# A change to a kernel

A Trainium2 kernel in raw Bass. Each change is traced through the code before it is run; then its result is given, and at the end why.

## The inputs

From the reference program:

~~~python
kernel_name = 'mk_prb_d1_jaxref_r8_e23d6b'
~~~

The reference program's inputs, by name, type and shape:

~~~text
L0_attn_x: float32 [16, 256, 128]
L0_attn_w_q: float32 [128, 128]
L0_attn_s_q: float32 []
L0_attn_b_q: float32 [128]
L0_attn_w_k: float32 [128, 128]
L0_attn_s_k: float32 []
L0_attn_b_k: float32 [128]
L0_attn_w_v: float32 [128, 128]
L0_attn_s_v: float32 []
L0_attn_b_v: float32 [128]
L0_attn_w_o: float32 [128, 128]
L0_attn_s_o: float32 []
L0_attn_b_o: float32 [128]
L0_ffn_k0: bool [256, 512]
L0_ffn_k1: bool [512, 512]
L0_ffn_k2: bool [512, 128]
L0_ffn_s0: float32 []
L0_ffn_s1: float32 []
L0_ffn_s2: float32 []
~~~

## The kernel

This version passes the check below. Parts that the changes do not touch are left out, as marked.

~~~python
import itertools
from contextlib import ExitStack
import concourse.bass as bass
from concourse import mybir
BATCH, SEQ, HID = 16, 256, 128
HEADS, DH = 16, 8
HALF = HEADS // 2
FEAT = 512
P = 128
TT = SEQ // P
FB = FEAT // P
PARTS = 2
ROWS = DH * PARTS * PARTS
MROWS = ROWS + PARTS
TILE = P // 2
COLS = HALF * SEQ
QUARTER = HALF // 2
HROWS = PARTS * QUARTER * TT
GROUP = 4
GROUPS = HEADS // GROUP
VC = 32
# ... lines 22 to 28 left out
K_UP = 2.0 ** 14
SCORE_UP = 2.0 ** 28
# ... lines 31 to 36 stand in the diff
        "l0b": 1, "qk": 1, "l1b": 1,
        "max1": 2, "l2": 2, "v": 2, "xT": 2, "l1a": 2}
class Step:
    def __init__(self, first):
        self.first = first
    def has(self, lag):
        return 0 <= self.first - lag < BATCH
    def batch(self, lag):
        return self.first - lag
    def par(self, lag):
        return self.batch(lag) % 2
    def third(self, lag):
        return self.batch(lag) % 3
    def wait(self, eng, sem, per_batch, lag, k):
        v = per_batch * self.batch(lag) + k
        if v > 0:
            eng.wait_ge(sem, v)
    def wait_dma(self, eng, sems, lag, later=1):
# ... lines 55 to 62 stand in the diff
    ALU, ACT, AX = mybir.AluOpType, mybir.ActivationFunctionType, mybir.AxisListType
    q_scratch = nc.dram_tensor("q_scratch", (2 * DH, PARTS, HALF, SEQ), f16, kind="Internal").ap()
    k_scratch = nc.dram_tensor("k_scratch", (2 * DH, PARTS, HALF, SEQ), f16, kind="Internal").ap()
    with ExitStack() as ctx:
        def sb(name, shape, dt):
            return ctx.enter_context(nc.sbuf_tensor(name, shape, dt))
        def sem(name):
            return ctx.enter_context(nc.semaphore(name))
        w_sb = sb("w_sb", [P, 4, HID], f32)
        bqkv_sb = sb("bqkv_sb", [P, 3], f32)
        bo_sb = sb("bo_sb", [P, 1, HID], f32)
        sc_sb = sb("sc_sb", [P, 7], f32)
# ... lines 75 to 81 left out
        sc_down = sb("sc_down", [P, 3], f32)
        sgn = sb("sgn", [P, 8], f32)
        ffn_scale = sb("ffn_scale", [P, 1], f32)
        ident = sb("ident", [P, P], f32)
# ... lines 86 to 95 left out
        exp_scale = sb("exp_scale", [P, 1], f32)
# ... lines 97 to 105 left out
        xres = [sb(f"xres{n}", [P, TT, HID], f32) for n in range(2)]
        xT = [sb(f"xT{n}", [P, SEQ], f32) for n in range(2)]
# ... lines 108 to 113 left out
        neg_max = sb("neg_max", [P, 2, 2, QUARTER, TT], f32)
# ... lines 115 to 117 left out
        v_ext = [sb(f"v_ext{n}", [P, TT, HEADS, VC], f32) for n in range(2)]
        r0_hi = sb("r0_hi", [P, FB, SEQ], f16)
        r0_lo = sb("r0_lo", [P, FB, SEQ], f16)
        r1_hi = sb("r1_hi", [P, FB, SEQ], f16)
        r1_lo = sb("r1_lo", [P, FB, SEQ], f16)
        ffn = [sb(f"ffn{n}", [P, TT, HID], f32) for n in range(2)]
# ... lines 124 to 126 left out
        probs = [sb(f"probs{n}", [P, GROUP, TT, SEQ], f32) for n in range(GROUPS)]
        turned = sb("turned", [P, GROUPS, SEQ // TURN, VC], f32)
        rden = sb("rden", [P, GROUPS, SEQ // TURN], f32)
        ctxn = sb("ctxn", [P, SEQ // TURN, GROUPS, DH], f32)
        ctx_back = sb("ctx_back", [P, SEQ], f32)
        ctxT = sb("ctxT", [P, SEQ], f32)
        outs = [sb(f"outs{n}", [P, TT, HID], f32) for n in range(2)]
        def bank(name, count=1):
            return ctx.enter_context(nc.psum_tensor(name, [P, count * 2 * SEQ], f32))
# ... lines 136 to 146 stand in the diff
        bo_loaded = sem("bo_loaded")
        ffn_weights_loaded = sem("ffn_weights_loaded")
        x_loaded = [sem(f"x_loaded{n}") for n in range(2)]
        hi_stored = sem("hi_stored")
        lo_stored = sem("lo_stored")
        rows_loaded = sem("rows_loaded")
        max_rows_loaded = [sem(f"max_rows_loaded{n}") for n in range(2)]
        out_stored = [sem(f"out_stored{n}") for n in range(2)]
# ... lines 155 to 179 left out
        xres_ready = sem("xres_ready")
# ... lines 181 to 187 left out
        s_psum = sem("s_psum")
        max_ready = sem("max_ready")
        max_hi_ready = sem("max_hi_ready")
        max_parts_ready = sem("max_parts_ready")
        max_part_zeroed = sem("max_part_zeroed")
        maxT_psum = sem("maxT_psum")
        max_rows_ready = sem("max_rows_ready")
        v_psum = sem("v_psum")
        v_ready = sem("v_ready")
# ... lines 197 to 199 left out
        l1_psum = sem("l1_psum")
        r1_hi_ready = sem("r1_hi_ready")
        r1_ready = sem("r1_ready")
        l2_psum = sem("l2_psum")
        ffn_ready = sem("ffn_ready")
        y_ready = sem("y_ready")
# ... lines 206 to 213 stand in the diff
        o_psum = sem("o_psum")
        out_ready = sem("out_ready")
        N_ATTN_DMAS = 3
        N_FFN_DMAS = 3
# ... lines 218 to 223 stand in the diff
            engine.tensor_tensor(xT_lo[s.par(lag)][:, :], xT[s.par(lag)][:, :], xT_hi[s.par(lag)][:, :],
                                 ALU.subtract).then_inc(xT_split, 1)
        def split_qk(s, engine, eng, lag):
            s.wait(eng, hi_ready, 1, lag, 1)
            s.wait(eng, lo_stored, 16 * 2, lag + 1, 16 * 2)
            engine.tensor_tensor(qk_part[:, 1, :, :], qk[:, :, :], qk_part[:, 0, :, :], ALU.subtract
                                 ).then_inc(lo_ready, 1)
        def store_q(s, eng, part, ready, stored):
            s.wait(eng, ready, 1, -1, 1)
            eng.dma_start(q_scratch[:, part], qk_part[:, part, 0, :]).then_inc(stored, 16)
        def load_q_rows(s, eng, lag):
            s.wait(eng, hi_stored, 32, lag, 32)
            s.wait(eng, lo_stored, 32, lag, 32)
            for par in range(2):
                q_src = q_scratch[par * DH:(par + 1) * DH].rearrange("d (a x) e t -> (d a) x (e t)", x=1)
                eng.dma_start(q_rows[s.third(lag)][par * TILE:par * TILE + ROWS, :],
                              q_src.to_broadcast([DH * PARTS, PARTS, COLS])).then_inc(rows_loaded, 16)
        @block.sync
        def _(sp):
# ... lines 243 to 294 left out
            def load_k_rows(s, b, stored):
                s.wait(sp, stored, 32, -1, 32)
                for par in range(2):
                    first = par * TILE + b
                    k_src = k_scratch[par * DH:(par + 1) * DH, b:b + 1].rearrange("d x e t -> d x (e t)")
                    sp.dma_start(k_rows[s.third(-1)][first:first + ROWS - b:PARTS, :],
                                 k_src.to_broadcast([DH, PARTS, COLS])).then_inc(rows_loaded, 16)
            def store_max(s, lag, half):
                for par in range(2):
                    sp.dma_start(q_rows[s.third(lag)][par * TILE + ROWS:par * TILE + MROWS,
                                                    half * COLS // 2:(half + 1) * COLS // 2],
                                 max_rows[half][par * HROWS:(par + 1) * HROWS, :]).then_inc(max_rows_loaded[half], 16)
            def load_weights():
                u32 = mybir.dt.uint32
                for dst, src, loaded in (
                        (w_sb[:, :, :], w4, attn_weights_loaded),
                        (sc_sb[:, :], sc7.to_broadcast([P, 7]), attn_weights_loaded),
                        (bqkv_sb[:, :], bqkv, attn_weights_loaded),
                        (k0_sb[:, :, :].bitcast(u32), k0.rearrange("(a p) f -> p a f", p=P), ffn_weights_loaded),
                        (k1_sb[:, :, :].bitcast(u32), k1.rearrange("(a p) f -> p a f", p=P), ffn_weights_loaded),
# ... lines 315 to 321 stand in the diff
        def _(pool):
            def step(s):
                if s.has(0) and s.first != 0:
# ... lines 325 to 347 left out
                if s.first == -1:
                    for n in range(2):
                        nc.gpsimd.memset(max_part[n][:, :], 0.0).then_inc(max_part_zeroed, 1)
                    for n in range(2):
                        nc.gpsimd.memset(v_ext[n][:, :, :, :], 0.0).then_inc(v_zeroed, 1)
                    pool.wait_ge(v_zeroed, 2)
                    pool.wait_ge(max_part_zeroed, 2)
# ... lines 355 to 377 stand in the diff
                s.wait(pool, max_ready, HALF, lag, QUARTER * (half + 1))
                s.wait(pool, maxT_psum, 2, lag + 1, half + 1)
                nc.gpsimd.tensor_scalar(max_down[:, :, :], full.rearrange("p x h t -> p x (h t)"), 1.0 / MAX_UP, None,
                                        ALU.mult).then_inc(max_hi_ready, 1)
                nc.gpsimd.tensor_scalar(part[:, :, 0].rearrange("p x h t -> p x (h t)"),
                                        full.rearrange("p x h t -> p x (h t)"), 1.0 / MAX_UP, None, ALU.mult
                                        ).then_inc(max_hi_ready, 1)
                s.wait(pool, max_hi_ready, 4, lag, 2 * half + 2)
                nc.gpsimd.tensor_tensor(part[:, :, 1].rearrange("p x h t -> p x (h t)"), max_down[:, :, :],
                                        part[:, :, 0].rearrange("p x h t -> p x (h t)"), ALU.subtract
                                        ).then_inc(max_parts_ready, 1)
            def residual(s):
# ... lines 390 to 392 left out
                s.wait(pool, y_ready, 1, 2, 1)
                nc.gpsimd.tensor_tensor(xres[s.par(0)][:, :, :], xin[s.par(0)][:, :, :],
                                        bo_sb[:, :, :].to_broadcast([P, TT, HID]), ALU.add
                                        ).then_inc(xres_ready, 1)
# ... lines 397 to 399 left out
            nc.gpsimd.memset(ident[:, :], 0.0).then_inc(ident_zeroed, 1)
            nc.gpsimd.memset(ident16[:, :], 0.0).then_inc(ident_zeroed, 1)
            pool.wait_ge(ident_zeroed, 2)
            for m in (ident, ident16):
                nc.gpsimd.affine_select(out=m[:, :], in_=m[:, :], compare_op=ALU.not_equal, fill=1.0, base=0,
                                        pattern=[[-1, P]], channel_multiplier=1).then_inc(ident_ready, 1)
# ... lines 406 to 412 stand in the diff
                nc.scalar.activation(dst[:, 2 * k:2 * k + 2, :].rearrange("p m t -> p (m t)"), b[:, :],
                                     ACT.Relu).then_inc(ready, 1)
            def step(s):
                for j in range(HALF):
                    if s.has(2):
# ... lines 418 to 433 stand in the diff
                        relu_hi(0, psum("l0a"), r0_hi, r0_hi_ready)
# ... lines 435 to 445 stand in the diff
                    if j == 4 and s.has(-1):
                        s.wait(act, xT_psum, 1, -1, 1)
                        s.wait(act, v_psum, 1, 1, 1)
                        s.wait(act, l0_psum, 2, 1, 2)
                        for dst in (xT, xT_hi):
                            nc.scalar.activation(dst[s.par(-1)][:, :], psum("xT")[:, TT * HID:], ACT.Copy, scale=X_UP
                                                 ).then_inc(xT_copied, 1)
# ... lines 453 to 473 stand in the diff
                        s.wait(act, qk_psum, 1, -1, 1)
                        s.wait(act, lo_ready, 1, 0, 1)
                        for n in range(2):
                            nc.scalar.activation(qk[:, n, :], psum("qk")[:, n * SEQ:(n + 1) * SEQ], ACT.Identity,
                                                 scale=rows_scale[:, n:n + 1], bias=rows_bias[:, n:n + 1]
# ... lines 479 to 484 left out
                    if j == 7 and s.has(0):
                        s.wait(act, l1_psum, 2, 0, 1)
                        s.wait(act, l2_psum, 1, 1, 1)
                        relu_hi(0, psum("l1a"), r1_hi, r1_hi_ready)
            def second_layer_weights(half):
                act.wait_ge(signs_ready, 1)
                act.wait_ge(ffn_weights_loaded, 16 * N_FFN_DMAS)
                blocks = slice(half * FB // 2, (half + 1) * FB // 2)
# ... lines 493 to 509 stand in the diff
                s.wait_dma(dve, x_loaded, -1)
                for t in range(TT):
                    nc.vector.bn_stats(stats[:, t, :], xin[s.par(-1)][:, t, :]).then_inc(ln_step, 1)
            def relu_lo(k, b, hi, lo, ready):
                nc.vector.scalar_tensor_tensor(
                    out=lo[:, 2 * k:2 * k + 2, :].rearrange("p m t -> p (m t)"), in0=b[:, :], scalar=0.0,
                    in1=hi[:, 2 * k:2 * k + 2, :].rearrange("p m t -> p (m t)"),
                    op0=ALU.max, op1=ALU.subtract).then_inc(ready, 1)
            def step(s):
                if s.first == -1:
# ... lines 520 to 523 left out
                    for tt in range(TT):
                        last = nc.vector.tensor_scalar(xn[:, tt, :], xin[0][:, tt, :], meanvar[:, tt, 0:1],
                                                       rstd[:, tt:tt + 1], ALU.subtract, ALU.mult)
                    last.then_inc(xn_ready, 1)
# ... lines 528 to 531 left out
                for j in range(HALF):
                    if s.has(1):
# ... lines 534 to 542 stand in the diff
                        s.wait(dve, r1_hi_ready, 2, 1, 2)
                        s.wait(dve, l2_psum, 1, 2, 1)
                        relu_lo(1, psum("l1b"), r1_hi, r1_lo, r1_ready)
                    if j == 1 and s.has(-1) and s.first != -1:
                        moments(s)
# ... lines 548 to 565 stand in the diff
                    if j == 4 and s.first == 0:
                        third_layer_weights()
# ... lines 568 to 580 stand in the diff
                        s.wait(dve, lo_ready, 1, 0, 1)
                        nc.vector.tensor_copy(qk_part[:, 0, :, :], qk[:, :, :]).then_inc(hi_ready, 1)
                    if j == 7 and s.first == -1:
                        split_qk(s, nc.vector, dve, -1)
                    if j == 7 and s.has(0):
                        s.wait(dve, r1_hi_ready, 2, 0, 1)
                        s.wait(dve, l2_psum, 1, 1, 1)
                        relu_lo(0, psum("l1a"), r1_hi, r1_lo, r1_ready)
            def moments(s):
                s.wait(dve, xn_ready, 1, 0, 1)
                s.wait(dve, ln_step, TT, -1, TT)
                for tt in range(TT):
# ... lines 593 to 601 stand in the diff
                nc.vector.tensor_scalar(sc_down[:, :], sc_sb[:, 0:3], 1.0 / X_UP, None, ALU.mult
# ... lines 603 to 610 left out
                nc.vector.tensor_scalar(sgn[:, 6:7], sgn[:, 1:2], -W1_DOWN, None, ALU.mult).then_inc(signs_ready, 1)
                nc.vector.tensor_tensor(sgn[:, 2:4], sgn[:, 0:2], s01, ALU.mult).then_inc(setup_step, 1)
            def first_layer_weights():
# ... lines 614 to 617 left out
                nc.vector.tensor_scalar(w0[:, :], w0d[:, :], sgn[:, 4:5], None, ALU.mult).then_inc(w0_ready, 1)
            def row_scales():
# ... lines 620 to 652 left out
                nc.vector.reciprocal(most_qk[:, :], score_up[:, :]).then_inc(bound_step, 1)
                dve.wait_ge(bound_step, 11)
                nc.vector.tensor_tensor(up[:, 0:1], up[:, 0:1], most_qk[:, :], ALU.mult).then_inc(bound_step, 1)
# ... lines 656 to 660 left out
            def third_layer_weights():
                nc.vector.scalar_tensor_tensor(out=ffn_scale[:, :], in0=sgn[:, 2:3], scalar=FFN_SCALE,
                                               in1=sgn[:, 3:4], op0=ALU.mult, op1=ALU.mult).then_inc(setup_step, 1)
                nc.vector.tensor_scalar(w2[:, :, :], k2_sb[:, :, :], 2.0, -1.0, ALU.mult, ALU.add)
# ... lines 665 to 671 stand in the diff
            USERS = [("max1", 2, max_rows_ready, 2, 2), ("l0a", 0, r0_ready, 2, 1), ("l2", 1, ffn_ready, 1, 1),
                     ("l0b", 0, r0_ready, 2, 2), ("v", 1, v_ready, 1, 1), ("xT", -1, xT_copied, 2, 2),
                     ("max0", 1, max_rows_ready, 2, 1), ("qk", -1, qk_scaled, 2, 2), ("o", 3, out_ready, 1, 1),
                     ("l1a", 0, r1_ready, 2, 1), ("l1b", 0, r1_ready, 2, 2)]
            def take_bank(s, name):
                users = [u for u in USERS if WORK[u[0]] == WORK[name]]
                at = [u[0] for u in users].index(name)
                for back in range(1, len(users) + 1):
                    _, lag, done, per_batch, k = users[(at - back) % len(users)]
                    lag += 1 if back > at else 0
                    if s.has(lag):
                        s.wait(pe, done, per_batch, lag, k)
                        break
                return psum(name)
            def rows_of(rows, n, head, lines):
# ... lines 687 to 702 stand in the diff
                        c = (TT * par + kt) * SEQ
                        last = mm(dst[:, c:c + SEQ], k[:, kt * P:(kt + 1) * P], q, start=True, stop=True)
                last.then_inc(st_psum, 1)
            def scores_for_max(s, j):
                if j == 0:
# ... lines 708 to 714 stand in the diff
                        c = (TT * par + qt) * SEQ
                        last = mm(dst[:, c:c + SEQ], q[:, qt * P:(qt + 1) * P], k, start=True, stop=True)
                last.then_inc(s_psum, 1)
            def context(s, lag, half):
                s.wait(pe, probs_ready, HALF, lag, QUARTER * (half + 1))
# ... lines 720 to 735 stand in the diff
                    c = (2 * k + m) * P
                    for n, part in enumerate((xT_hi, xT_lo)):
                        last = mm(b[:, m * SEQ:(m + 1) * SEQ], w0[:, c:c + P], part[s.par(0)][:, :],
                                  start=n == 0, stop=n == 1)
                last.then_inc(l0_psum, 1)
            def layer1_block(b, m):
                for kk in range(FB):
                    for n, part in enumerate((r0_hi, r0_lo)):
                        last = mm(b[:, (m % 2) * SEQ:(m % 2 + 1) * SEQ], w1[:, kk, m * P:(m + 1) * P],
                                  part[:, kk, :], start=kk == n == 0, stop=kk == FB - 1 and n == 1)
                return last
            def layer2_tile(b, t):
                for kk in range(FB):
                    for n, part in enumerate((r1_hi, r1_lo)):
# ... lines 750 to 758 stand in the diff
                        pe.wait_ge(ones_loaded, 96)
                    if s.has(1):
                        scores_for_max(s, j)
# ... lines 762 to 768 stand in the diff
                        if s.first == 0:
                            pe.wait_ge(w0_ready, 1)
                        s.wait(pe, xT_split, 1, 0, 1)
                        layer0(s, 0, take_bank(s, "l0a"))
# ... lines 773 to 790 stand in the diff
                        for tt in range(TT):
                            c = (TT + tt) * P
                            last = nc.tensor.transpose(b[:, c:c + P], xn[:, tt, :], ident[:, :])
                        last.then_inc(xT_psum, 1)
                    if j == 3 and s.first == -1:
                        pe.wait_ge(most_ready, 1)
                        mm(work[0][:, 2:3], ones_f32[:, :], most_qk[:, :], start=True, stop=True
                           ).then_inc(most_psum, 1)
                        keep_warm(WARM_QK)
# ... lines 800 to 806 stand in the diff
                        for n in range(2):
                            last = mm(b[:, n * SEQ:(n + 1) * SEQ], w_sb[:, n, :], xT[s.par(-1)][:, :],
# ... lines 809 to 820 stand in the diff
                        s.wait(pe, r0_ready, 2, 0, 2)
                        if s.has(1):
                            s.wait(pe, v_ready, 1, 1, 1)
                        layer1_block(take_bank(s, "l1a"), 0)
                    if j == 7 and s.has(0):
                        layer1_block(psum("l1a"), 1).then_inc(l1_psum, 1)
# ... lines 827 to 837 left out
            pe.wait_ge(ones_ready, 3)
# ... lines 839 to 845 stand in the diff
    import numpy as np
# ... lines 847 to 856 left out
    arrays = {
        "x": np.asarray(L0_attn_x),
        "w4": w4,
        "bqkv": np.stack([by_parity_dim_head(L0_attn_b_q), by_parity_dim_head(L0_attn_b_k), by_tile_group(L0_attn_b_v)],
                         axis=1),
# ... lines 862 to 876 left out
~~~

## The check

Each version is built for the chip and then run in the instruction-level simulator with its race detector on. The run must end, and the outputs must be finite and agree with the reference within bounds. A version can fail by a data race, a semaphore race, a deadlock, NaN or inf, wrong values, a read of memory that it has not written, or a refusal by the build. The simulator fills memory that was never written with NaN and refuses most reads of bytes that still belong to an earlier tile.

## Change 1, to the kernel above

~~~diff
--- before.py
+++ after.py
@@ -31,6 +31,7 @@
 MAX_UP = 2.0 ** 14
 FFN_SCALE = 2.0 * 2.0 * 2.0 / (X_UP * W0_DOWN * W1_DOWN)
 FIRST_STEP, LAST_STEP = -2, BATCH + 3
+LAST_STEADY = BATCH - 1
 WARM_START, WARM_QK, WARM_ROWS = 16, 6, 4
 TURN = 32
 WORK = {"l0a": 0, "max0": 0, "o": 0,
@@ -55,8 +56,8 @@
         v = 16 * (self.batch(lag) // 2 + later)
         if v > 0:
             eng.wait_ge(sems[self.par(lag)], v)
-def run_steps(eng, step):
-    for i in range(FIRST_STEP, LAST_STEP + 1):
+def run_steps(step, last):
+    for i in range(FIRST_STEP, last + 1):
         step(Step(i))
 def build(nc, x, w4, bqkv, bo, sc7, k0, k1, k2, out):
     f32, bf16, f16, u8 = mybir.dt.float32, mybir.dt.bfloat16, mybir.dt.float16, mybir.dt.uint8
@@ -136,11 +137,14 @@
         s_pair = bank("s_pair", 2)
         st_pair = bank("st_pair", 2)
         ctx_bank = bank("ctx_bank")
-        work = [bank(f"work{n}") for n in range(3)]
+        work_pair = bank("work_pair", 2)
+        work = [work_pair[:, 0:2 * SEQ], work_pair[:, 2 * SEQ:], bank("work2")]
         def max_pairs(b):
             return [st_pair, s_pair] if b == 0 else [s_pair]
-        def exp_pairs(b):
-            return [st_pair, s_pair] if b == BATCH - 1 else [st_pair]
+        def last_max_pair(j):
+            return [s_pair, st_pair, s_pair, st_pair, work_pair, s_pair, st_pair, work_pair][j]
+        def last_exp_pair(n):
+            return st_pair if n == 0 else [s_pair, st_pair, work_pair][(n - 1) % 3]
         def psum(name):
             return work[WORK[name]]
         attn_weights_loaded = sem("attn_weights_loaded")
@@ -206,8 +210,11 @@
         st_psum = sem("st_psum")
         probs_ready = sem("probs_ready")
         ctx_psum = sem("ctx_psum")
+        last_ctx_psum = sem("last_ctx_psum")
         ctx_turned = sem("ctx_turned")
         rden_ready = sem("rden_ready")
+        last_rden_ready = sem("last_rden_ready")
+        last_ctxn_ready = sem("last_ctxn_ready")
         ctxn_ready = sem("ctxn_ready")
         ctx_back_ready = sem("ctx_back_ready")
         ctxT_ready = sem("ctxT_ready")
@@ -218,6 +225,8 @@
         LOADS = 16 * 8
         MAX_LOADS = 16 * 2
         block = ctx.enter_context(nc.Block())
+        def wait_group(s, eng, lag, g):
+            eng.wait_ge(last_ctx_psum, (3 - lag) * GROUPS + g - 1)
         def split_xT(s, engine, eng, lag):
             s.wait(eng, xT_copied, 2, lag, 2)
             s.wait(eng, l0_psum, 2, lag + 2, 2)
@@ -315,7 +324,7 @@
                         (k2_sb[:, :, :].bitcast(u32), k2.rearrange("(a p) f -> p a f", p=P), ffn_weights_loaded),
                         (bo_sb[:, 0, :], bo.to_broadcast([P, HID]), bo_loaded)):
                     sp.dma_start(dst, src).then_inc(loaded, 16)
-            run_steps(sp, step)
+            run_steps(step, LAST_STEP)
             for n in range(2):
                 sp.wait_ge(out_stored[n], 16 * BATCH // 2)
         @block.gpsimd
@@ -355,23 +364,39 @@
                     for n in range(2):
                         nc.gpsimd.memset(v_ext[n][:, :, :, DH:DH + 1], 1.0).then_inc(v_ones_ready, 1)
                 if s.has(2):
-                    s.wait(pool, ffn_ready, 1, 2, 1)
-                    s.wait(pool, xres_ready, 1, 2, 1)
-                    s.wait(pool, out_ready, 1, 4, 1)
-                    nc.gpsimd.tensor_tensor(y[s.par(2)][:, :, :], ffn[s.par(2)][:, :, :], xres[s.par(2)][:, :, :],
-                                            ALU.add).then_inc(y_ready, 1)
+                    add_ffn(s, 2)
                 if s.has(0):
                     residual(s)
                 if s.has(3):
-                    s.wait(pool, rden_ready, 1, 3, 1)
                     s.wait(pool, ctx_turned, 2, 3, 2)
-                    s.wait(pool, ctx_back_ready, 1, 4, 1)
-                    nc.gpsimd.tensor_tensor(
-                        ctxn[:, :, :, :].rearrange("p b g d -> p g b d"), turned[:, :, :, 0:DH],
-                        rden[:, :, :].unsqueeze(3).to_broadcast([P, GROUPS, SEQ // TURN, DH]), ALU.mult
-                        ).then_inc(ctxn_ready, 1)
+                    normalise(s, 3, GROUPS)
                 if s.has(1):
                     split_max(s, 1, 0)
+            def drain(s):
+                add_ffn(s, 2)
+                split_max(s, 2, 1)
+                split_max(s, 1, 0)
+                split_max(s, 1, 1)
+                s.wait(pool, ctx_turned, 2, 3, 2)
+                normalise(s, 3, GROUPS)
+                s.wait(pool, ctx_turned, 2, 2, 2)
+                normalise(s, 2, GROUPS)
+                add_ffn(s, 1)
+                s.wait(pool, ctx_turned, 2, 1, 2)
+                normalise(s, 1, GROUPS - 1)
+            def add_ffn(s, lag):
+                s.wait(pool, ffn_ready, 1, lag, 1)
+                s.wait(pool, xres_ready, 1, lag, 1)
+                s.wait(pool, out_ready, 1, lag + 2, 1)
+                nc.gpsimd.tensor_tensor(y[s.par(lag)][:, :, :], ffn[s.par(lag)][:, :, :], xres[s.par(lag)][:, :, :],
+                                        ALU.add).then_inc(y_ready, 1)
+            def normalise(s, lag, groups):
+                s.wait(pool, rden_ready, 1, lag, 1)
+                s.wait(pool, ctx_back_ready, 1, lag + 1, 1)
+                nc.gpsimd.tensor_tensor(
+                    ctxn[:, :, 0:groups, :].rearrange("p b g d -> p g b d"), turned[:, 0:groups, :, 0:DH],
+                    rden[:, 0:groups, :].unsqueeze(3).to_broadcast([P, groups, SEQ // TURN, DH]), ALU.mult
+                    ).then_inc(ctxn_ready, 1)
             def split_max(s, lag, half):
                 full = neg_max[:, half]
                 part = max_part[half][:, 0:2 * HROWS].rearrange("p (x r h t) -> p x r h t", x=2, r=PARTS, h=QUARTER)
@@ -406,7 +431,8 @@
             nc.gpsimd.memset(ones[:, :], MAX_UP).then_inc(ones_ready, 1)
             nc.gpsimd.memset(zeros[:, :], 0.0).then_inc(ones_ready, 1)
             nc.gpsimd.memset(ones_f32[:, :], 1.0).then_inc(ones_ready, 1)
-            run_steps(pool, step)
+            run_steps(step, LAST_STEADY)
+            drain(Step(BATCH))
         @block.scalar
         def _(act):
             def relu_hi(k, b, dst, ready):
@@ -418,16 +444,13 @@
                         s.wait(act, st_psum, HALF, 2, j + 1)
                         if j % QUARTER == 0:
                             s.wait(act, ctx_psum, 2, 3, j // QUARTER + 1)
-                        pairs = exp_pairs(s.batch(2))
-                        nc.scalar.activation(
-                            probs[j // 2][:, j % 2 * 2:j % 2 * 2 + 2, :, :].rearrange("p h k q -> p (h k q)"),
-                            pairs[j % len(pairs)][:, :], ACT.Exp, scale=exp_scale[:, :]).then_inc(probs_ready, 1)
+                        exps(j, st_pair)
                     if j == 0 and s.has(1):
                         s.wait(act, l1_psum, 2, 1, 2)
                         s.wait(act, l2_psum, 1, 2, 1)
                         relu_hi(1, psum("l1b"), r1_hi, r1_hi_ready)
                     if j == 0 and s.has(2):
-                        copy_max(s, 2, 1)
+                        copy_max(s, 2, 1, psum("max1"))
                     if j == 2 and s.has(0):
                         s.wait(act, l1_psum, 2, 1, 2)
                         s.wait(act, l0_psum, 2, 0, 1)
@@ -435,11 +458,7 @@
                     if j == 2 and s.has(1):
                         if s.first == 1:
                             act.wait_ge(w2_ready, 1)
-                        s.wait(act, l2_psum, 1, 1, 1)
-                        s.wait(act, y_ready, 1, 3, 1)
-                        nc.scalar.activation(ffn[s.par(1)][:, :, :].rearrange("p t c -> p (t c)"),
-                                             psum("l2")[:, 0:TT * HID], ACT.Copy, scale=ffn_scale[:, :]
-                                             ).then_inc(ffn_ready, 1)
+                        ffn_out(s)
                     if j == 3 and s.has(0):
                         s.wait(act, l0_psum, 2, 0, 2)
                         relu_hi(1, psum("l0b"), r0_hi, r0_hi_ready)
@@ -453,21 +472,14 @@
                     if j == 4 and s.first == 0:
                         load_q_rows(s, act, 0)
                     if j == 4 and s.has(1):
-                        s.wait(act, v_psum, 1, 1, 1)
                         s.wait(act, ctx_psum, 2, 3, 2)
                         if s.first == 1:
                             act.wait_ge(v_ones_ready, 2)
-                        nc.scalar.activation(
-                            v_ext[s.par(1)][:, :, :, 0:DH],
-                            psum("v")[:, 0:TT * HID].rearrange("p (t h d) -> p t h d", t=TT, d=DH), ACT.Copy
-                        ).then_inc(v_ready, 1)
+                        values(s)
                     if j == 4 and s.has(3):
-                        s.wait(act, ctx_back_ready, 1, 3, 1)
-                        s.wait(act, o_psum, 1, 4, 1)
-                        nc.scalar.activation(ctxT[:, :], ctx_back[:, :], ACT.Identity, scale=sc_down[:, 2:3],
-                                             bias=bqkv_sb[:, 2:3]).then_inc(ctxT_ready, 1)
+                        scale_context(s, 3)
                     if j == 5 and s.has(1):
-                        copy_max(s, 1, 0)
+                        copy_max(s, 1, 0, psum("max0"))
                     if j == 6 and s.has(-1):
                         if s.first == -1:
                             act.wait_ge(rows_scale_ready, 3)
@@ -493,17 +505,67 @@
                 nc.scalar.activation(w1[:, blocks, :].rearrange("p a f -> p (a f)"),
                                      k1_sb[:, blocks, :].rearrange("p a f -> p (a f)"), ACT.Identity,
                                      scale=sgn[:, 5:6], bias=sgn[:, 6:7]).then_inc(w1_ready, 1)
-            def copy_max(s, lag, half):
+            def exps(j, pair):
+                nc.scalar.activation(
+                    probs[j // 2][:, j % 2 * 2:j % 2 * 2 + 2, :, :].rearrange("p h k q -> p (h k q)"),
+                    pair[:, :], ACT.Exp, scale=exp_scale[:, :]).then_inc(probs_ready, 1)
+            def ffn_out(s):
+                s.wait(act, l2_psum, 1, 1, 1)
+                s.wait(act, y_ready, 1, 3, 1)
+                nc.scalar.activation(ffn[s.par(1)][:, :, :].rearrange("p t c -> p (t c)"),
+                                     psum("l2")[:, 0:TT * HID], ACT.Copy, scale=ffn_scale[:, :]
+                                     ).then_inc(ffn_ready, 1)
+            def values(s):
+                s.wait(act, v_psum, 1, 1, 1)
+                nc.scalar.activation(
+                    v_ext[s.par(1)][:, :, :, 0:DH],
+                    psum("v")[:, 0:TT * HID].rearrange("p (t h d) -> p t h d", t=TT, d=DH), ACT.Copy
+                ).then_inc(v_ready, 1)
+            def scale_context(s, lag):
+                s.wait(act, ctx_back_ready, 1, lag, 1)
+                s.wait(act, o_psum, 1, lag + 1, 1)
+                nc.scalar.activation(ctxT[:, :], ctx_back[:, :], ACT.Identity, scale=sc_down[:, 2:3],
+                                     bias=bqkv_sb[:, 2:3]).then_inc(ctxT_ready, 1)
+            def drain(s):
+                def last_exps(lag, j):
+                    s.wait(act, st_psum, HALF, lag, j + 1)
+                    if lag == 1 or j >= QUARTER:
+                        if j % 2 == 0:
+                            wait_group(s, act, lag + 1, j // 2)
+                    elif j == 0:
+                        s.wait(act, ctx_psum, 2, 3, 1)
+                    exps(j, last_exp_pair((2 - lag) * HALF + j))
+                last_exps(2, 0)
+                s.wait(act, l1_psum, 2, 1, 2)
+                s.wait(act, l2_psum, 1, 2, 1)
+                relu_hi(1, psum("l1b"), r1_hi, r1_hi_ready)
+                copy_max(s, 2, 1, work[2])
+                ffn_out(s)
+                copy_max(s, 1, 0, work[2])
+                wait_group(s, act, 3, 3)
+                values(s)
+                for j in range(1, 5):
+                    last_exps(2, j)
+                copy_max(s, 1, 1, work[2])
+                scale_context(s, 3)
+                for j in range(5, HALF):
+                    last_exps(2, j)
+                for j in range(HALF):
+                    last_exps(1, j)
+                scale_context(s, 2)
+                scale_context(s, 1)
+            def copy_max(s, lag, half, b):
                 s.wait(act, maxT_psum, 2, lag, half + 1)
                 s.wait(act, max_rows_loaded[half], MAX_LOADS, lag + 1, MAX_LOADS)
-                src = psum(f"max{half}")[:, :].bitcast(f16)
+                src = b[:, :].bitcast(f16)
                 nc.scalar.activation(max_rows[half][:, :], src[0:2 * HROWS, 0:P], ACT.Copy
                                      ).then_inc(max_rows_ready, 1)
             act.wait_ge(half_ready, 2)
             nc.scalar.activation(table_load[:, :], eps[:, :], ACT.Exp)
             act.wait_ge(attn_weights_loaded, 16 * N_ATTN_DMAS)
             nc.scalar.activation(w_abs[:, :, :], w_sb[:, 0:2, :], ACT.Abs).then_inc(w_abs_ready, 1)
-            run_steps(act, step)
+            run_steps(step, LAST_STEADY)
+            drain(Step(BATCH))
         @block.vector
         def _(dve):
             def token_stats(s):
@@ -534,9 +596,7 @@
                         s.wait(dve, s_psum, HALF, 1, j + 1)
                         s.wait(dve, max_parts_ready, 2, 2, j // QUARTER + 1)
                         pairs = max_pairs(s.batch(1))
-                        nc.vector.tensor_reduce(out=neg_max[:, j // QUARTER, :, j % QUARTER, :],
-                                                in_=pairs[j % len(pairs)][:, :].rearrange("p (x q k) -> p x q k", x=2, q=TT),
-                                                op=ALU.max, axis=AX.X, negate=True).then_inc(max_ready, 1)
+                        maxima(j, pairs[j % len(pairs)])
                     if j == 0 and s.has(-1) and s.first != -1:
                         token_stats(s)
                     if j == 1 and s.has(1):
@@ -548,18 +608,13 @@
                     if j == 1 and s.has(3):
                         turn_context(s, 3, 1)
                     if j == 2 and s.has(3):
-                        s.wait(dve, ctx_turned, 2, 3, 2)
-                        s.wait(dve, ctxn_ready, 1, 4, 1)
-                        nc.vector.reciprocal(rden[:, :, :], turned[:, :, :, DH]).then_inc(rden_ready, 1)
+                        denominators(s, 3, GROUPS)
                     if j == 3 and s.has(0):
                         s.wait(dve, l1_psum, 2, 1, 2)
                         s.wait(dve, r0_hi_ready, 2, 0, 1)
                         relu_lo(0, psum("l0a"), r0_hi, r0_lo, r0_ready)
                     if j == 4 and s.has(3):
-                        s.wait(dve, ctxn_ready, 1, 3, 1)
-                        s.wait(dve, ctxT_ready, 1, 4, 1)
-                        nc.vector.transpose(ctx_back[:, :], ctxn[:, :, :, :].rearrange("p b g d -> p (b g d)")
-                                            ).then_inc(ctx_back_ready, 1)
+                        turn_back(s, 3)
                     if j == 4 and s.has(0):
                         s.wait(dve, r0_hi_ready, 2, 0, 2)
                         relu_lo(1, psum("l0b"), r0_hi, r0_lo, r0_ready)
@@ -568,13 +623,7 @@
                     if j == 5 and s.has(2):
                         turn_context(s, 2, 0)
                     if j == 6 and s.has(3):
-                        s.wait(dve, o_psum, 1, 3, 1)
-                        s.wait(dve, y_ready, 1, 3, 1)
-                        s.wait_dma(dve, out_stored, 3, later=0)
-                        nc.vector.scalar_tensor_tensor(
-                            out=outs[s.par(3)][:, :, :].rearrange("p t c -> p (t c)"), in0=psum("o")[:, 0:TT * HID],
-                            scalar=sc_sb[:, 3:4], in1=y[s.par(3)][:, :, :].rearrange("p t c -> p (t c)"),
-                            op0=ALU.mult, op1=ALU.add).then_inc(out_ready, 1)
+                        finish(s, 3, psum("o"))
                     if j == 7 and s.has(-1):
                         s.wait(dve, qk_scaled, 2, -1, 2)
                         s.wait(dve, hi_stored, 32, 0, 32)
@@ -593,9 +642,71 @@
                     nc.vector.bn_aggr(meanvar[:, tt, :], stats[:, tt, :]).then_inc(meanvar_ready, 1)
             def turn_context(s, lag, half):
                 s.wait(dve, ctx_psum, 2, lag, half + 1)
+                turn_groups(s, lag, 2 * half, 2)
+            def turn_groups(s, lag, first, count):
                 s.wait(dve, ctxn_ready, 1, lag + 1, 1)
-                nc.vector.transpose(turned[:, 2 * half:2 * half + 2, :, :].rearrange("p g b c -> p (g b c)"),
-                                    ctx_bank[:, :]).then_inc(ctx_turned, 1)
+                c = first % 2 * SEQ
+                nc.vector.transpose(turned[:, first:first + count, :, :].rearrange("p g b c -> p (g b c)"),
+                                    ctx_bank[:, c:c + count * SEQ]).then_inc(ctx_turned, 1)
+            def maxima(j, pair):
+                nc.vector.tensor_reduce(out=neg_max[:, j // QUARTER, :, j % QUARTER, :],
+                                        in_=pair[:, :].rearrange("p (x q k) -> p x q k", x=2, q=TT),
+                                        op=ALU.max, axis=AX.X, negate=True).then_inc(max_ready, 1)
+            def denominators(s, lag, groups):
+                s.wait(dve, ctx_turned, 2, lag, 2)
+                s.wait(dve, ctxn_ready, 1, lag + 1, 1)
+                nc.vector.reciprocal(rden[:, 0:groups, :], turned[:, 0:groups, :, DH]).then_inc(rden_ready, 1)
+            def turn_back(s, lag):
+                s.wait(dve, ctxn_ready, 1, lag, 1)
+                s.wait(dve, ctxT_ready, 1, lag + 1, 1)
+                nc.vector.transpose(ctx_back[:, :], ctxn[:, :, :, :].rearrange("p b g d -> p (b g d)")
+                                    ).then_inc(ctx_back_ready, 1)
+            def finish(s, lag, b):
+                s.wait(dve, o_psum, 1, lag, 1)
+                s.wait(dve, y_ready, 1, lag, 1)
+                s.wait_dma(dve, out_stored, lag, later=0)
+                nc.vector.scalar_tensor_tensor(
+                    out=outs[s.par(lag)][:, :, :].rearrange("p t c -> p (t c)"), in0=b[:, 0:TT * HID],
+                    scalar=sc_sb[:, 3:4], in1=y[s.par(lag)][:, :, :].rearrange("p t c -> p (t c)"),
+                    op0=ALU.mult, op1=ALU.add).then_inc(out_ready, 1)
+            def drain(s):
+                for j in range(HALF):
+                    s.wait(dve, s_psum, HALF, 1, j + 1)
+                    s.wait(dve, max_parts_ready, 2, 2, j // QUARTER + 1)
+                    maxima(j, last_max_pair(j))
+                    if j == 1:
+                        s.wait(dve, r1_hi_ready, 2, 1, 2)
+                        s.wait(dve, l2_psum, 1, 2, 1)
+                        relu_lo(1, psum("l1b"), r1_hi, r1_lo, r1_ready)
+                wait_group(s, dve, 3, 3)
+                turn_groups(s, 3, 2, 2)
+                denominators(s, 3, GROUPS)
+                turn_back(s, 3)
+                wait_group(s, dve, 2, 1)
+                turn_groups(s, 2, 0, 2)
+                finish(s, 3, work[2])
+                wait_group(s, dve, 2, 3)
+                turn_groups(s, 2, 2, 2)
+                denominators(s, 2, GROUPS)
+                turn_back(s, 2)
+                wait_group(s, dve, 1, 1)
+                turn_groups(s, 1, 0, 2)
+                wait_group(s, dve, 1, 2)
+                turn_groups(s, 1, 2, 1)
+                denominators(s, 1, GROUPS - 1)
+                wait_group(s, dve, 1, 3)
+                turn_groups(s, 1, 3, 1)
+                dve.wait_ge(ctx_turned, 2 * BATCH + 1)
+                nc.vector.reciprocal(rden[:, GROUPS - 1, :], turned[:, GROUPS - 1, :, DH]).then_inc(last_rden_ready, 1)
+                dve.wait_ge(last_rden_ready, 1)
+                s.wait(dve, ctx_back_ready, 1, 2, 1)
+                nc.vector.tensor_tensor(ctxn[:, :, GROUPS - 1, :], turned[:, GROUPS - 1, :, 0:DH],
+                                        rden[:, GROUPS - 1, :].unsqueeze(2).to_broadcast([P, SEQ // TURN, DH]),
+                                        ALU.mult).then_inc(last_ctxn_ready, 1)
+                dve.wait_ge(last_ctxn_ready, 1)
+                turn_back(s, 1)
+                finish(s, 2, work[2])
+                finish(s, 1, work[2])
             def scale_signs():
                 s01 = sc_sb[:, 4:6]
                 dve.wait_ge(attn_weights_loaded, 16 * N_ATTN_DMAS)
@@ -665,7 +776,8 @@
                 dve.wait_ge(setup_step, 5)
                 nc.vector.tensor_tensor(ffn_scale[:, :], ffn_scale[:, :], sc_sb[:, 6:7], ALU.mult
                                         ).then_inc(w2_ready, 1)
-            run_steps(dve, step)
+            run_steps(step, LAST_STEADY)
+            drain(Step(BATCH))
         @block.tensor
         def _(pe):
             mm = nc.tensor.matmul
@@ -687,16 +799,13 @@
                 base, c = head % 2 * TILE, head // 2 * SEQ
                 return rows[n][base:base + lines, c:c + SEQ]
             def scores_for_exp(s, lag, j):
-                b = s.batch(lag)
-                pairs = exp_pairs(b)
+                s.wait(pe, probs_ready, HALF, lag, j)
+                if s.batch(lag) == 0 and j == 0:
+                    s.wait(pe, max_ready, HALF, lag, HALF - 1)
+                exp_scores(s, lag, j, st_pair)
+            def exp_scores(s, lag, j, dst):
                 if j % QUARTER == 0:
                     s.wait(pe, max_rows_loaded[j // QUARTER], MAX_LOADS, lag, MAX_LOADS)
-                s.wait(pe, probs_ready, HALF, lag, j if j == 0 else j + 1 - len(pairs))
-                if b == 0 and j == 0:
-                    s.wait(pe, max_ready, HALF, lag, HALF - 1)
-                if b == BATCH - 1 and j == 1:
-                    s.wait(pe, max_ready, HALF, lag, HALF)
-                dst = pairs[j % len(pairs)]
                 for kt in range(TT):
                     for par in range(2):
                         q, k = (rows_of(rows, s.third(lag), 2 * j + par, MROWS) for rows in (q_rows, k_rows))
@@ -708,7 +817,8 @@
                     s.wait(pe, rows_loaded, LOADS, 1, LOADS)
                 pairs = max_pairs(s.batch(1))
                 s.wait(pe, max_ready, HALF, 1, j + 1 - len(pairs))
-                dst = pairs[j % len(pairs)]
+                max_scores(s, j, pairs[j % len(pairs)])
+            def max_scores(s, j, dst):
                 for qt in range(TT):
                     for par in range(2):
                         q, k = (rows_of(rows, s.third(1), 2 * j + par, MROWS) for rows in (q_rows, k_rows))
@@ -720,16 +830,18 @@
                 s.wait(pe, ctx_turned, 2, lag, half)
                 if half == 0:
                     s.wait(pe, v_ready, 1, lag, 1)
-                for g in range(2 * half, 2 * half + 2):
-                    for kt in range(TT):
-                        for j in range(GROUP):
-                            last = mm(ctx_bank[VC * j:VC * (j + 1), g % 2 * SEQ:(g % 2 + 1) * SEQ],
-                                      v_ext[s.par(lag)][:, kt, GROUP * g + j, :],
-                                      probs[g][:, j, kt, :], start=kt == 0, stop=kt == TT - 1)
-                last.then_inc(ctx_psum, 1)
-            def max_to_rows(s, lag, half):
+                context_group(s, lag, 2 * half)
+                context_group(s, lag, 2 * half + 1).then_inc(ctx_psum, 1)
+            def context_group(s, lag, g):
+                for kt in range(TT):
+                    for j in range(GROUP):
+                        last = mm(ctx_bank[VC * j:VC * (j + 1), g % 2 * SEQ:(g % 2 + 1) * SEQ],
+                                  v_ext[s.par(lag)][:, kt, GROUP * g + j, :],
+                                  probs[g][:, j, kt, :], start=kt == 0, stop=kt == TT - 1)
+                return last
+            def max_to_rows(s, lag, half, b):
                 s.wait(pe, max_parts_ready, 2, lag, half + 1)
-                b = take_bank(s, f"max{half}")[:, :].bitcast(f16)
+                b = b[:, :].bitcast(f16)
                 nc.tensor.transpose(b[:, 0:P], max_part[half][:, :], ident16[:, :]).then_inc(maxT_psum, 1)
             def layer0(s, k, b):
                 for m in range(2):
@@ -750,9 +862,103 @@
                         last = mm(b[:, t * HID:(t + 1) * HID], part[:, kk, t * P:(t + 1) * P], w2[:, kk, :],
                                   start=kk == n == 0, stop=kk == FB - 1 and n == 1)
                 return last
-            def keep_warm(n, b=None):
+            def layer2(s, b):
+                s.wait(pe, r1_ready, 2, 1, 2)
+                layer2_tile(b, 0)
+                layer2_tile(b, 1).then_inc(l2_psum, 1)
+            def values(s, b):
+                for kt in range(TT):
+                    last = mm(b[:, kt * HID:(kt + 1) * HID], xT[s.par(1)][:, kt * P:(kt + 1) * P],
+                              w_sb[:, 2, :], start=True, stop=True)
+                last.then_inc(v_psum, 1)
+            def output(s, lag, b):
+                s.wait(pe, ctxT_ready, 1, lag, 1)
+                for q in range(TT):
+                    last = mm(b[:, q * HID:(q + 1) * HID], ctxT[:, q * P:(q + 1) * P], w_sb[:, 3, :],
+                              start=True, stop=True)
+                last.then_inc(o_psum, 1)
+            def drain(s):
+                b = work[2]
+                def maxima(j):
+                    if j == 1:
+                        s.wait(pe, probs_ready, HALF, 2, 1)
+                    elif j == 4:
+                        s.wait(pe, r1_ready, 2, 1, 2)
+                        s.wait(pe, out_ready, 1, 4, 1)
+                        s.wait(pe, max_rows_ready, 2, 2, 1)
+                    else:
+                        s.wait(pe, max_ready, HALF, 1, {0: 0, 2: 1, 3: 2}.get(j, j - 2))
+                    max_scores(s, j, last_max_pair(j))
+                def exps(lag, j):
+                    n = (2 - lag) * HALF + j
+                    if n <= 3:
+                        s.wait(pe, max_ready, HALF, 1, n + 5)
+                    else:
+                        s.wait(pe, probs_ready, HALF, 2, n - 2)
+                    exp_scores(s, lag, j, last_exp_pair(n))
+                def group(lag, g):
+                    if lag < 3:
+                        s.wait(pe, probs_ready, HALF, lag, 2 * g + 2)
+                    if lag == 1:
+                        s.wait(pe, v_ready, 1, 1, 1)
+                    if g % 2 == 0:
+                        s.wait(pe, ctx_turned, 2, lag, g // 2)
+                    if lag == 1 and g == 3:
+                        s.wait(pe, ctx_turned, 2, lag, 2)
+                    context_group(s, lag, g).then_inc(last_ctx_psum, 1)
+                maxima(0)
+                layer1_block(psum("l1b"), 3).then_inc(l1_psum, 1)
+                maxima(1)
+                maxima(2)
+                group(3, 2)
+                s.wait(pe, r1_ready, 2, 1, 1)
+                max_to_rows(s, 2, 1, b)
+                maxima(3)
+                maxima(4)
+                group(3, 3)
+                s.wait(pe, max_rows_ready, 2, 2, 2)
+                layer2(s, b)
+                maxima(5)
+                maxima(6)
+                s.wait(pe, ffn_ready, 1, 1, 1)
+                max_to_rows(s, 1, 0, b)
+                maxima(7)
+                s.wait(pe, max_rows_ready, 2, 1, 1)
+                values(s, b)
+                exps(2, 1)
+                exps(2, 2)
+                exps(2, 3)
+                exps(2, 4)
+                group(2, 0)
+                exps(2, 5)
+                s.wait(pe, v_ready, 1, 1, 1)
+                max_to_rows(s, 1, 1, b)
+                exps(2, 6)
+                group(2, 1)
+                exps(2, 7)
+                exps(1, 0)
+                s.wait(pe, max_rows_ready, 2, 1, 2)
+                output(s, 3, b)
+                exps(1, 1)
+                group(2, 2)
+                exps(1, 2)
+                group(2, 3)
+                exps(1, 3)
+                exps(1, 4)
+                group(1, 0)
+                exps(1, 5)
+                group(1, 1)
+                exps(1, 6)
+                exps(1, 7)
+                group(1, 2)
+                s.wait(pe, out_ready, 1, 3, 1)
+                output(s, 2, b)
+                group(1, 3)
+                s.wait(pe, out_ready, 1, 2, 1)
+                output(s, 1, b)
+            def keep_warm(n):
                 for _ in range(n):
-                    nc.tensor.transpose((st_pair if b is None else b)[:, 0:P], ident[:, :], ident[:, :])
+                    nc.tensor.transpose(st_pair[:, 0:P], ident[:, :], ident[:, :])
             def step(s):
                 for j in range(HALF):
                     if s.first == 1 and j == 0:
@@ -762,7 +968,7 @@
                     if j == 0 and s.has(1):
                         layer1_block(psum("l1b"), 3).then_inc(l1_psum, 1)
                     if j == 0 and s.has(2):
-                        max_to_rows(s, 2, 1)
+                        max_to_rows(s, 2, 1, take_bank(s, "max1"))
                     if j == 1 and s.has(3):
                         context(s, 3, 1)
                     if j == 2 and s.has(0):
@@ -773,18 +979,11 @@
                     if j == 2 and s.has(1):
                         if s.first == 1:
                             pe.wait_ge(w2_ready, 1)
-                        s.wait(pe, r1_ready, 2, 1, 2)
-                        b = take_bank(s, "l2")
-                        layer2_tile(b, 0)
-                        layer2_tile(b, 1).then_inc(l2_psum, 1)
+                        layer2(s, take_bank(s, "l2"))
                     if j == 3 and s.has(0):
                         layer0(s, 1, take_bank(s, "l0b"))
                     if j == 3 and s.has(1):
-                        b = take_bank(s, "v")
-                        for kt in range(TT):
-                            last = mm(b[:, kt * HID:(kt + 1) * HID], xT[s.par(1)][:, kt * P:(kt + 1) * P],
-                                      w_sb[:, 2, :], start=True, stop=True)
-                        last.then_inc(v_psum, 1)
+                        values(s, take_bank(s, "v"))
                     if j == 3 and s.has(-1):
                         b = psum("xT") if s.has(1) else take_bank(s, "xT")
                         s.wait(pe, xn_ready, 1, -1, 1)
@@ -800,7 +999,7 @@
                     if j == 4 and s.has(2):
                         context(s, 2, 0)
                     if j == 5 and s.has(1):
-                        max_to_rows(s, 1, 0)
+                        max_to_rows(s, 1, 0, take_bank(s, "max0"))
                     if j == 5 and s.has(-1):
                         b = take_bank(s, "qk")
                         s.wait(pe, xT_copied, 2, -1, 2)
@@ -809,12 +1008,7 @@
                                       start=True, stop=True)
                         last.then_inc(qk_psum, 1)
                     if j == 6 and s.has(3):
-                        b = take_bank(s, "o")
-                        s.wait(pe, ctxT_ready, 1, 3, 1)
-                        for q in range(TT):
-                            last = mm(b[:, q * HID:(q + 1) * HID], ctxT[:, q * P:(q + 1) * P], w_sb[:, 3, :],
-                                      start=True, stop=True)
-                        last.then_inc(o_psum, 1)
+                        output(s, 3, take_bank(s, "o"))
                     if j == 6 and s.has(0):
                         if s.first == 0:
                             pe.wait_ge(w1_ready, 2)
@@ -839,7 +1033,8 @@
             for n in range(2):
                 last = mm(work[0][:, n:n + 1], w_abs[:, n, :], ones_f32[:, 0:1], start=True, stop=True)
             last.then_inc(w_sum_psum, 1)
-            run_steps(pe, step)
+            run_steps(step, LAST_STEADY)
+            drain(Step(BATCH))
 def kernel(L0_attn_x, L0_attn_w_q, L0_attn_s_q, L0_attn_b_q, L0_attn_w_k, L0_attn_s_k, L0_attn_b_k,
            L0_attn_w_v, L0_attn_s_v, L0_attn_b_v, L0_attn_w_o, L0_attn_s_o, L0_attn_b_o,
            L0_ffn_k0, L0_ffn_k1, L0_ffn_k2, L0_ffn_s0, L0_ffn_s1, L0_ffn_s2):
~~~

### Trace

1. Hunks in order.
- `LAST_STEADY = 15`; `run_steps(step, last)`.
- PSUM: `work_pair` (two banks) replaces work0 and work1, and `last_max_pair` and `last_exp_pair` choose pairs.
- New semaphores `last_ctx_psum`, `last_rden_ready`, `last_ctxn_ready`; helper `wait_group`.
- Sync keeps `LAST_STEP`.
- Pool: `add_ffn`, `normalise`, `drain`.
- ACT: `exps`, `ffn_out`, `values`, `scale_context`, `drain`; `copy_max` takes a bank.
- DVE: `turn_groups`, `maxima`, `denominators`, `turn_back`, `finish`, `drain`.
- PE: `exp_scores`, `max_scores`, `context_group`, `layer2`, `values`, `output`, `drain`; `max_to_rows` takes a bank.
- Each compute engine then runs steps -2..15 and `drain(Step(16))`: lag 1 is batch 15, lag 2 is batch 14, lag 3 is batch 13.

2. PSUM space: `s_pair` 2, `st_pair` 2, `ctx_bank` 1, `work_pair` 2, `work2` 1, eight banks in total. Each half of `work_pair` is 512 fp32, one bank, so single matmuls stay in a bank. This fits.

3. Is every batch's work issued once? Pool in step 15 did `add_ffn` of 13, `split_max(1,0)` of 14 and `normalise` of 12. Its drain does ffn 14 and 15, splits 14h1, 15h0 and 15h1, and normalise 13, 14 and three groups of 15. DVE does the fourth group of 15. ACT and DVE line up likewise. PE starts with `exps(2, 1)`; the `exps(2, 0)` scores must come from step 15. The call site of `scores_for_exp` is left out, and its lag argument suits an early issue, so nothing printed contradicts this.

4. Does `wait_group` count right? Increments come in the order (3,2)=1, (3,3)=2, (2,0)=3, (2,1)=4, (2,2)=5, (2,3)=6, (1,0)=7, (1,1)=8, (1,2)=9, (1,3)=10. The formula `(3 - lag) * GROUPS + g - 1` gives 2 for (3,3), 4 for (2,1), 10 for (1,3). It matches. ACT overwriting `probs[2]` for batch 14 waits for (3,2)=1, the last reader from batch 13.

5. `ctx_turned`: batch 14 ends at 30; batch 15 gives 31, 32, 33. `group(1, 3)` waits for 32, so PE does not write `ctx_bank` while DVE transposes group 2. The reciprocal waits for `2 * BATCH + 1` = 33. `group(3, 2)` has no probs wait of its own, but `maxima(1)` ahead of it waited for `probs_ready` 113, past batch 13's 112. That closes.

6. Score pairs in the max phase. `maxima(0)` waits for `max_ready` 120, so `s_pair` is free. `maxima(1)` waits for probs 113, freeing `st_pair`. j=2 and j=3 wait for 121 and 122. j=4 takes `work_pair`: `r1_ready` 32 frees l1b, `out_ready` 13 frees o of batch 12, and `max_rows_ready` 29 frees max0 of batch 14. j=5, 6, 7 wait for 123, 124, 125, the earlier readers of their pairs. All pairs are guarded. In the exp phase n=1, 2, 3 wait for 126, 127, 128, and n=4 waits for probs 114. These are guarded too.

7. `work2` in the drain: `r1_ready` 31 frees l1a, then max1 of 14 (`max_rows_ready` 30), l2 (`ffn_ready` 16), max0 of 15 (31), v (`v_ready` 16), max1 of 15 (32), then three outputs parted by `out_ready` 14 and 15. Each write follows its previous reader.

8. What waits did the moved code lose? The old path for maxima was `scores_for_max`, which still reads `if j == 0:` followed by `s.wait(pe, rows_loaded, LOADS, 1, LOADS)`, and ends with `max_scores(...)`. The wait stays in the wrapper. The drain calls `max_scores(s, j, last_max_pair(j))` directly.

9. Numbers: LOADS = 128. In step 15 the wrapper waits for batch 14: 128·14+128 = 1920. Batch 15 needs 128·15+128 = 2048. `maxima(0)` in the drain takes the `else` arm and waits only for `max_ready` 120, which says DVE finished batch 14. It then reads `q_rows[0]` and `k_rows[0]` (15 % 3 = 0).

10. Who writes those bytes? Among others `load_q_rows` and `load_k_rows`, by DMAs incrementing `rows_loaded`, for batch 15 from qk made in step 14. Could another wait order them before PE? In the drain, `exp_scores` waits for `max_rows_loaded`, another semaphore and only later. DVE's `max_ready` chain for batch 14 waits on `s_psum` and `max_parts_ready`, neither depending on batch 15's row loads. `hi_stored` and `lo_stored` order the stores into scratch, not the loads out of it. Left-out lines hold other steps of sync and PE, but no printed wait reaches 2048 for PE. Program order on the issuing queue does not help: the Trainium skill's DMA page says data has landed only when the full completion increment has arrived.

11. Does timing close it? The loads are issued about a step earlier, so the values are probably right, but nothing orders the matmul reads after the DMA writes, and a race detector judges the ordering.

12. Deadlock check, briefly: `exps(1, 0)` precedes `output(s, 3, b)` on PE and needs sync's `store_max` of batch 15 half 0. Sync's order is left out. In the old schedule that store came from j=5 and the output of lag 3 from j=6, so the natural order holds. `exps(1, 4)` comes after `output(s, 3, b)`, so a step-17 store after that output also works.

13. Weighing: bank, group and context counters all agree. The drain's reads of batch 15's `q_rows` and `k_rows` have lost their `rows_loaded` wait, on every schedule. The forecast is a data race between the row-loading DMAs and the first max-score matmuls in `drain`.

Verdict before the run: it fails with a data race (chance of passing: 10 in 100).

### Result

The version failed with a data race.

~~~text
RaceCondition: Single-core race (core 0)
READ(k_rows0) without proper synchronization with prior op WRITE(k_rows0) that updates rows_loaded to 2032, but this READ only waited on rows_loaded >= 1920. The prior op is SDMA packets on HWDGE queue of SP (qSPDynamicHW) engines 0,1,2,3,4,5,6,7 (#282 on engine 0).
Prior Instruction I-555 :  SP DMACopy wait:S[lo_stored]>=512 out=[dt.float16@k_rows0_set+2048:[[4096, 16], [1, 1], [1, 2048]]] in=[dt.float16@k_scratch_set+2048:[[4096, 8], [0, 2], [1, 2048]]] queue=qSPDynamicHW mode=Copy oob_is_err=True cce_op=AluOpType.bypass single_packet=False ant_dge_precooked=False  update:S[rows_loaded]+=16
Current Instruction I-6147 :  PE Matmult wait:S[max_ready]>=120 out=[dt.float32@s_pair_set:[[1024, 128], [1, 256]]] in=[dt.float16@k_rows0_set:[[2048, 34], [1, 256]], dt.float16@q_rows0_set:[[2048, 34], [1, 128]]] start_tensor_calc=True stop_tensor_calc=True tile_size=(64, 128) tile_position=(0, 0) 
~~~

## Trying a fix

Step 9 found this fault: `maxima(0)` is the message's Matmult with `max_ready` >= 120. Its `k_rows0` read is covered only to `rows_loaded` 1920, while I-555 raises it to 2032. Full landing of all eight loads needs 2048, once, before `maxima(0)`.

~~~diff
--- before.py
+++ after.py
@@ -880,4 +880,5 @@
             def drain(s):
                 b = work[2]
+                s.wait(pe, rows_loaded, LOADS, 1, LOADS)
                 def maxima(j):
                     if j == 1:
~~~

With lag 1 being batch 15, the new wait is 128 * 15 + 128 = 2048, ahead of every matmul in `drain`, so all row loads precede the reads. The old wrapper waited for the same count at j = 0, so a deadlock is unlikely, though part of the sync order is left out. No space changes. The remaining risk is a fault in the long drain that this race hid; the printed bank, context and group counters agree. Chance of passing: 85 in 100.

The patched version passed the check.

The run confirms that the one added wait closes the race and that the drain then finishes with right values in the simulator; the patched version was not run on a chip. It cures the fault: the drain's first read of the new rows now follows their full load count, as in the steady steps. The drain, its pairs and its group semaphores all stay. No other printed direct call of `max_scores` lacks the wait.

## Why change 1 failed

The deciding rule is that a read must be ordered after the DMA writes that fill its buffer, and the Trainium skill's DMA page accepts only the full completion increment as proof that data has landed. Before the change, every batch's max scores went through `scores_for_max`, whose `j == 0` wait gave that order. On a chip PE may otherwise read batch 12's rows; a wrong result there is not run.

The trace in hindsight. Steps 8 to 10 decided it and hold: the wait left in the wrapper, the count short by one batch, and buffer index 0.

Step 3 (the call that issues `exps(2, 0)`), step 11 ("about a step earlier") and step 12 (the order of sync's stores) rested on left-out lines. The patched version keeps the rest of the drain and passes, so the simulator met no deadlock and no second fault in it.

To carry over. When a loop's last trips are unrolled and call an inner helper split off from a wrapper, list each wait that stayed in the wrapper and compute the value it would have had on those trips; the first read of the new buffer must come after the full count of the DMA loads that fill it, by that wait or by another that already gives the order.
